# A change to a kernel

A Trainium2 kernel in Tile. Each change is traced through the code before it is run; then its result is given, and at the end why.

## The inputs

From the reference program:

~~~python
kernel_name = 'mk_perceiver_d2_seqx_r2_9aad09'
~~~

The reference program's inputs, by name, type and shape:

~~~text
x: float32 [16, 64, 512]
ctx_512: float32 [16, 1601, 256]
L0_xattn_Wq: float32 [512, 512]
L0_xattn_bq: float32 [512]
L0_xattn_Wk: float32 [256, 512]
L0_xattn_bk: float32 [512]
L0_xattn_Wv: float32 [256, 512]
L0_xattn_bv: float32 [512]
L0_xattn_Wo: float32 [512, 512]
L0_xattn_bo: float32 [512]
L0_attn_W_logA: float32 [16, 1, 32]
L0_attn_b_logA: float32 [16, 1]
L0_attn_W_XBC: float32 [16, 160, 32]
L0_attn_b_XBC: float32 [16, 160]
L0_attn_W_gate: float32 [16, 32, 32]
L0_attn_b_gate: float32 [16, 32]
L0_attn_W_out: float32 [512, 512]
L0_attn_b_out: float32 [512]
L0_ffn_router_w: float32 [16, 512]
L0_ffn_router_b: float32 [16]
L0_ffn_w1: float32 [2048, 512]
L0_ffn_b1: float32 [2048]
L0_ffn_w2: float32 [512, 2048]
L0_ffn_b2: float32 [512]
L1_xattn_Wq: float32 [512, 512]
L1_xattn_bq: float32 [512]
L1_xattn_Wk: float32 [256, 512]
L1_xattn_bk: float32 [512]
L1_xattn_Wv: float32 [256, 512]
L1_xattn_bv: float32 [512]
L1_attn_Wq: float32 [512, 64]
L1_attn_Wk: float32 [512, 64]
L1_attn_Wv: float32 [512, 512]
L1_ffn_w_gate: float32 [1536, 512]
L1_ffn_w_up: float32 [1536, 512]
L1_ffn_w_down: float32 [512, 1536]
~~~

## The kernel

This version passes the check below. Parts that the changes do not touch are left out, as marked.

~~~python
import math
from contextlib import ExitStack
import concourse.bass as bass
import concourse.tile as tile
from concourse import mybir
from concourse._compat import with_exitstack
from concourse.masks import make_identity
F32 = mybir.dt.float32
AF = mybir.ActivationFunctionType
ALU = mybir.AluOpType
AX = mybir.AxisListType
PSUM = bass.MemoryType.PSUM
P = 128
B, LQ, D = 16, 64, 512
NT = B * LQ
G = NT // P
LK, CD = 1601, 256
KC = (LK + P - 1) // P
FULL = (KC - 1) * P
KQ = ((0, 401), (401, 400), (801, 400), (1201, 400))
KB = ((0, 512), (512, 512), (1024, 512), (1536, 65))
NBLK, TOPK = 16, 4
FI = 1536
FC = FI // P
LN_EPS = 1e-5
NEG = -1.0e30
NORM0 = {18: (0,), 19: (1,), 20: (2,), 21: (3,), 27: (4,), 28: (5,)}
NPREP = 31
RND = 12582912.0
QMAX = 32767.0
C_BQ0, C_BK0, C_BB, C_BC, C_BG, C_B1, C_BQ1, C_BK1, NCOL = 0, 4, 8, 16, 24, 28, 44, 48, 52
R_BV0, R_BO0, R_BX, R_BOUT, R_B2, R_BV1, R_BA, R_RB, NROW = (
    0, 512, 1024, 1536, 2048, 2560, 3072, 3088, 3104)
def nkeys(c):
    return min(P, LK - c * P)
@with_exitstack
def perceiver_kernel(ctx: ExitStack, tc: tile.TileContext, x_d, ctxT_d, ctx_d, cols_d, rows_d,
# ... lines 38 to 41 left out
    def pool(stack, name, bufs=1, side="left", **kw):
        return stack.enter_context(
            tc.tile_pool(name=name, bufs=bufs, side=side, reuse_waits="tile", **kw))
    def mm(out, lhsT, rhs, start=True, stop=True):
        pe.matmul(out, lhsT=lhsT, rhs=rhs, start=start, stop=stop)
    turn = [0]
    def evac(out, in_):
        turn[0] += 1
        if turn[0] % 2:
            v.tensor_copy(out, in_)
        else:
            s.copy(out, in_)
    const = pool(ctx, "const")
    small = pool(ctx, "small", bufs=4)
    x = const.tile([P, G, D], F32, name="x", tag="x")
    cols = const.tile([P, NCOL], F32, name="cols", tag="cols")
    nc.sync.dma_start(out=cols, in_=cols_d)
    ident = const.tile([P, P], F32, name="ident", tag="ident")
    make_identity(nc, ident)
    eps = const.tile([P, 1], F32, name="eps", tag="eps")
    gp.memset(eps, LN_EPS)
    def col(at, n=1):
        return cols[:, at:at + n]
# ... lines 65 to 67 left out
    def load_w(name, src):
        n = src.shape[1]
        t = wpool.tile([P, n], F32, name=name, tag="w", padded_shape=[P, 2080])
        nc.sync.dma_start(out=t, in_=src)
        return t
    wkv0 = wpool.tile([P, 2048], F32, name="wkv0", tag="w", padded_shape=[P, 2080])
    nc.sync.dma_start(out=wkv0[:, :1024], in_=wkv0_d[:, :1024])
    rows = rpool.tile([P, NROW], F32, name="rows", tag="rows")
    def row(at, n=D):
        return rows[:, at:at + n]
    xnT = const.tile([P, 4, NT], F32, name="xnT", tag="xnT")
    lnp = pool(ctx, "lnp", bufs=2)
    st = const.tile([P, G, 6], F32, name="st", tag="st")
    mv = const.tile([P, G, 2], F32, name="mv", tag="mv")
    rstd = const.tile([P, G], F32, name="rstd", tag="rstd")
    def free(ins):
        return ins
    def ln_stats(g, pin=free):
        pin(v.bn_stats(st[:, g, :], x[:, g, :]))
        pin(v.bn_aggr(mv[:, g, :], st[:, g, :]))
    def ln_scale(g0, g1, pin=free):
        pin(s.activation(rstd[:, g0:g1], mv[:, g0:g1, 1], AF.Sqrt, bias=eps))
        pin(v.reciprocal(rstd[:, g0:g1], rstd[:, g0:g1]))
    def ln_norm(g, pin=free, xn=None):
        if xn is None:
            xn = lnp.tile([P, D], F32, name="xn", tag="xn")
        pin(v.tensor_scalar(xn, x[:, g, :], mv[:, g, 0:1], rstd[:, g:g + 1],
                            ALU.subtract, ALU.mult))
        return xn
    def ln_transpose(g, xn, ps_pool, pin=free, dst=None, seen=None):
        ps = ps_pool.tile([P, 4, P], F32, name="ps", tag="mm")
        for c in range(4):
            pin(pe.transpose(ps[:, c, :], xn[:, c * P:(c + 1) * P], ident))
        dst = xnT if dst is None else dst
        pin(s.copy(dst[:, :, g * P:(g + 1) * P], ps))
        if seen is not None:
            seen(g, ps)
    def ln_out(g, ps_pool, **kw):
        ln_transpose(g, ln_norm(g), ps_pool, **kw)
    def add_rows(bias, g0=0, g1=G):
        for g in range(g0, g1):
            gp.tensor_tensor(x[:, g, :], x[:, g, :], bias, ALU.add)
    dram = pool(ctx, "dram", space=bass.MemoryType.DRAM)
    grid = [dram.tile([P, 512], F32, name=f"grid{n}", tag=f"grid{n}") for n in range(3 * FC)]
# ... lines 112 to 116 left out
    def piece_load(n, prep):
        w = prep.tile([P, 16, 32], F32, name="w", tag="wraw")
        raw[n] = (w, prep.tile([P, 16], F32, name="wsc", tag="wsc"),
                  prep.tile([P, 16], F32, name="winv", tag="winv"))
        nc.sync.dma_start(out=w, in_=pieces[n].rearrange("p (b i) -> p b i", b=16))
    def piece_scale(n, pin=free):
        w, sc, inv = raw[n]
        pin(v.tensor_reduce(sc, w, AX.X, ALU.max, apply_absolute_value=True))
        pin(v.tensor_scalar(sc, sc, 1.0 / 7.0, 1e-12, ALU.mult, ALU.max))
        pin(v.reciprocal(inv, sc))
        pin(gp.tensor_tensor(w, w, inv.unsqueeze(2).to_broadcast([P, 16, 32]), ALU.mult))
    def piece_round(n, pin=free):
        w = raw[n][0]
        pin(v.tensor_scalar(w, w, RND, RND, ALU.add, ALU.subtract))
    def piece_store(n, pin=free):
        w, sc, inv = raw.pop(n)
        pin(gp.tensor_tensor(w, w, sc.unsqueeze(2).to_broadcast([P, 16, 32]), ALU.mult))
        nc.sync.dma_start(out=grid[n], in_=w.rearrange("p b i -> p (b i)"))
    with ExitStack() as st1:
# ... lines 136 to 139 left out
        def load_ctx(b):
            ctxT[b] = ctxp.tile([P, 2, LK], F32, name="ctxT", tag="ctxT")
            nc.sync.dma_start(out=ctxT[b], in_=ctxT_d[b].rearrange("(c p) k -> p c k", p=P))
        ones = qop.tile([P, P], F32, name="ones", tag="ones")
# ... lines 144 to 147 left out
        pin = tc.keep_in_program_order
        def pmm(out, lhsT, rhs, start=True, stop=True):
            pin(pe.matmul(out, lhsT=lhsT, rhs=rhs, start=start, stop=stop))
        kts, vts, sts, first, rms, nms, accs, avs = {}, {}, {}, {}, {}, {}, {}, {}
        def k_proj(u, i, z):
            b, c = u // 2, 2 * (u % 2) + i
            o, n = KQ[z]
            if z == 0:
                kts[u, i] = ktp.tile([P, LK], F32, name="kt", tag="kt")
            ps = ps_mm.tile([P, 512], F32, name="ps", tag="mm")
            for d in range(2):
                pmm(ps[:, :n], wkv0[:, 0, d, c * P:(c + 1) * P], ctxT[b][:, d, o:o + n],
                    d == 0, d == 1)
            pin(s.activation(kts[u, i][:, o:o + n], ps[:, :n], AF.Identity, bias=col(C_BK0 + c)))
        def v_proj(u, k):
            n = nkeys(k)
            b, e = u // 2, 256 * (u % 2)
            t = vts[u, k] = vp.tile([P, 256], F32, name="vt", tag="vt")
            ps = ps_mm.tile([P, 256], F32, name="ps", tag="mm")
            for i in range(2):
                pmm(ps[:n, :], ctxT[b][:, i, k * P:k * P + n], wkv0[:, 1, i, e:e + 256],
                    i == 0, i == 1)
            pin(v.tensor_tensor(t[:n, :], ps[:n, :], row(R_BV0 + e, 256)[:n, :], ALU.add))
        def flat(u):
            return sts[u]
        def by_head(t):
            return t.rearrange("p (r i j q) -> p r j i q", r=2, i=2, j=2)
        def scores(u, g):
            ks = range(4 * g, 4 * g + 4)
            last = KC - 1
            if g == 0:
                sts[u] = stp.tile([P, KC, 512], F32, name="st", tag="st")
            st = sts[u]
            sc = [ps_sc.tile([P, 4, 2 * P], F32, name="sc", tag=f"sc{r}") for r in range(2)]
            def one_chunk(out, k):
                n = nkeys(k)
                for i in range(2):
                    for r in range(2):
                        rows_ = slice(64 * r, 64 * r + 64)
                        pmm(out[r][:n, i * P:(i + 1) * P],
                            kts[u, i][rows_, k * P:k * P + n], qds[u % 2][rows_, i, :])
            for k in ks:
                one_chunk([sc[r][:, k - ks[0], :] for r in range(2)], k)
            if last == ks[-1] + 1:
                tail = [ps_mx.tile([P, 2 * P], F32, name="scl", tag="mx"),
                        ps_mm.tile([P, 2 * P], F32, name="scl", tag="mm")]
                one_chunk(tail, last)
            def keep(r):
                pin(s.copy(st[:, ks[0]:ks[-1] + 1, r * 256:(r + 1) * 256], sc[r]))
# ... lines 197 to 212 left out
        def diagonal(u):
            b, c = u // 2, 2 * (u % 2)
            for j in range(4):
                r = slice(32 * j, 32 * j + 32)
                pin(gp.tensor_copy(qds[u % 2][r, :, (j % 2) * LQ:(j % 2 + 1) * LQ],
                                   qo[r, c:c + 2, b * LQ:(b + 1) * LQ]))
        def first_max(u, r):
            if r == 0:
                rms[u] = mxp.tile([P, 2, 512], F32, name="rm", tag="rm")
            half = slice(r * 256, (r + 1) * 256)
            pin(v.tensor_tensor(rms[u][:, :, half], sts[u][:, 0:2, half], first[u][r][:, 2:4, :],
                                ALU.max))
        def last_max(u):
            k = KC - 1
            m = nkeys(k)
            pin(v.tensor_tensor(rms[u][:m, 0], rms[u][:m, 0], sts[u][:m, k, :], ALU.max))
            pin(v.tensor_tensor(rms[u][:, 0], rms[u][:, 0], rms[u][:, 1], ALU.max))
        def maxima(u):
            ps = ps_mx.tile([P, 4, P], F32, name="mt", tag="mx")
            for j in range(4):
                pin(pe.transpose(ps[:, j, :], rms[u][:, 0, j * P:(j + 1) * P], ident))
            nms[u] = mxp.tile([P, 4], F32, name="nm", tag="nm", bufs=2)
            pin(v.tensor_reduce(nms[u], ps, AX.X, ALU.max, negate=True))
        def shift(u):
            nb = ps_mx.tile([P, 4, P], F32, name="nb", tag="mx")
            for j in range(4):
                pin(pe.transpose(nb[:, j, :], nms[u][:, j:j + 1].to_broadcast([P, P]), ident))
            nb = nb.rearrange("p j e -> p (j e)")
            f = flat(u)
            for k in range(0, KC, 2):
                n = min(2, KC - k)
                m = nkeys(k + n - 1)
                pin(v.tensor_tensor(f[:m, k:k + n, :], f[:m, k:k + n, :],
                                    nb[:m].unsqueeze(1).to_broadcast([m, n, 512]), ALU.add))
        def exps(u, k):
# ... lines 248 to 253 left out
            if k == 2:
                accs[u] = mxp.tile([P, 2, 512], F32, name="acc", tag="acc")
                pin(gp.tensor_tensor(accs[u], f[:, 0:2, :], f[:, 2:4, :], ALU.add))
            elif 2 < k and n == 2:
                pin(gp.tensor_tensor(accs[u], accs[u], f[:, k:k + 2, :], ALU.add))
            elif n == 1:
                pin(gp.tensor_tensor(accs[u][:m, 0], accs[u][:m, 0], f[:m, k, :], ALU.add))
        def attend(u, i):
            st = sts[u]
            if i == 0:
                avs[u] = ps_av.tile([P, 2, 2, LQ], F32, name="av", tag="av")
            for k in range(KC):
                n = nkeys(k)
                for j in range(4):
                    e = (4 * i + j) * 32
                    pmm(avs[u][32 * j:32 * j + 32, 0, i, :], vts[u, k][:n, e:e + 32],
                        by_head(st[:n, k, :])[:, j // 2, j % 2, i, :], k == 0, k == KC - 1)
        def attend_chunk(u, k):
            st = sts[u]
            n = nkeys(k)
            if k == 0:
                t = ps_sc.tile([P, 2, 512], F32, name="av", tag="sc0")
                avs[u] = [t[:, 0, 0:LQ], t[:, 1, 0:LQ],
                          ps_sc.tile([P, 2, LQ], F32, name="av", tag="sc1")]
            for i in range(2):
                for j in range(4):
                    e = (4 * i + j) * 32
                    pmm(avs[u][i][32 * j:32 * j + 32, :], vts[u, k][:n, e:e + 32],
                        by_head(st[:n, k, :])[:, j // 2, j % 2, i, :], k == 0, k == KC - 1)
            for j in range(4):
                pmm(avs[u][2][32 * j:32 * j + 32, :, :], ones[:n, 0:32],
                    by_head(st[:n, k, :])[:, j // 2, j % 2, :, :], k == 0, k == KC - 1)
        def sum_up(u, t):
            for j in range(4):
                pmm(avs[u][32 * j:32 * j + 32, 1, :, :], ones[:, 0:32],
                    by_head(t)[:, j // 2, j % 2, :, :])
        def divide(u):
            b, hf = u // 2, u % 2
            rs = mxp.tile([P, 2, LQ], F32, name="rs", tag="rs")
            pin(v.reciprocal(rs, avs[u][:, 1]))
            pin(v.tensor_tensor(qo[:, 2 * hf:2 * hf + 2, b * LQ:(b + 1) * LQ], avs[u][:, 0], rs,
                                ALU.mult))
        def project(g, *between):
            po = ps_mm.tile([P, 512], F32, name="ps", tag="mm")
            for i in range(4):
                pmm(po, qo[:, i, g * P:(g + 1) * P], wo0[:, i, :], i == 0, i == 3)
                if i < len(between):
                    between[i]()
            pin(v.tensor_tensor(x[:, g, :], x[:, g, :], po, ALU.add))
        U = 2 * B
        ctxT[0] = ctxp.tile([P, 2, LK], F32, name="ctxT", tag="ctxT")
        for z, (o, n) in enumerate(KQ):
            nc.sync.dma_start(out=ctxT[0][:, :, o:o + n], in_=ctxT_d[0, :, o:o + n].rearrange(
                "(c p) k -> p c k", p=P))
# ... lines 308 to 318 left out
        with ExitStack() as stq:
            xtp = pool(stq, "xtp0")
            psq = pool(stq, "psq0", bufs=4, space=PSUM)
            xn0 = xtp.tile([P, 4, NT], F32, name="xn0", tag="xn0")
# ... lines 323 to 325 left out
            for g in range(G):
                ln_out(g, psq, dst=xn0)
            for h in range(2):
                for e in range(4):
                    ps = psq.tile([P, 512], F32, name="ps", tag="mm")
# ... lines 331 to 333 left out
                    v.tensor_scalar(qo[:, e, h * 512:(h + 1) * 512], ps, col(C_BQ0 + e),
                                    1.0 / math.sqrt(32), ALU.add, ALU.mult)
        wo0 = wpool.tile([P, 4, D], F32, name="wo0", tag="w", padded_shape=[P, 4, 520])
        for m in range(4):
# ... lines 338 to 346 left out
        qds = [mxp.tile([P, 2, P], F32, name="qd", tag=f"qd{i}") for i in range(2)]
# ... lines 348 to 352 left out
        for u in range(U + 1):
            old, new = u >= 1, u < U
            k_at = iter(range(0, KC, 2))
            def next_exps(n):
                for _ in range(n if old else 0):
                    exps(u - 1, next(k_at))
            def next_k(i, z):
                if old and new:
                    k_proj(u, i, z)
            def next_v(*ks):
                for k in ks:
                    v_proj(u, k)
# ... lines 365 to 368 left out
            if u < G:
                pin(gp.tensor_tensor(x[:, u, :], x[:, u, :], row(R_BO0), ALU.add))
            normed = [(g, ln_norm(g, pin)) for g in NORM0.get(u, ())]
            next_k(0, 0)
            if old and new:
                maxima(u - 1)
            next_k(0, 1)
            if not new:
                project(G - 2, lambda: maxima(u - 1), lambda: shift(u - 1))
                divide(u - 2)
                for k in range(0, KC, 2):
# ... lines 380 to 383 left out
                rs = mxp.tile([P, 2, LQ], F32, name="rs", tag="rs")
                pin(v.reciprocal(rs, avs[u - 1][2]))
                for i in range(2):
                    pin(v.tensor_tensor(qo[:, 2 * hf + i, b * LQ:(b + 1) * LQ], avs[u - 1][i],
                                        rs[:, i], ALU.mult))
                break
            if old:
# ... lines 391 to 394 left out
            for g, xn in normed:
                ln_transpose(g, xn, ps_mm, pin)
            next_k(0, 3)
            for z in range(4):
                next_k(1, z)
                next_exps((1, 1, 0, 2)[z])
            if old and u <= NPREP:
                piece_round(u - 1, pin)
            next_v(0, 1)
# ... lines 404 to 410 left out
            g = (u - 2) // 4
            if u >= 2 and (u - 2) % 4 == 3 and g < G - 2:
                project(g)
                ln_stats(g, pin)
                if g in (3, 5):
                    ln_scale(0 if g == 3 else 4, g + 1, pin)
            scores(u, 1)
            if old:
# ... lines 419 to 423 left out
            if u < NPREP:
                piece_scale(u, pin)
            if old and u <= NPREP:
                piece_store(u - 1, pin)
            scores(u, 2)
# ... lines 429 to 433 left out
            next_v(12)
            if u % 2 and u // 2 + 2 < B:
                load_ctx(u // 2 + 2)
        ln_stats(G - 2)
# ... lines 438 to 444 left out
    w1 = w1p.tile([P, 4, 2048], F32, name="w1", tag="w1")
    nc.sync.dma_start(out=w1, in_=w1_d.rearrange("p (c f) -> p c f", c=4))
    rw = w1p.tile([P, 4, NBLK], F32, name="rw", tag="rw")
    nc.sync.dma_start(out=rw, in_=rw_d.rearrange("p (c f) -> p c f", c=4))
    before = w1p.tile([P, NBLK, NBLK], F32, name="before", tag="before")
# ... lines 450 to 452 left out
    rwz = w1p.tile([P, 4, 32], F32, name="rwz", tag="rwz")
    gp.memset(rwz, 0.0)
    gp.tensor_copy(rwz[:, :, :NBLK], rw)
    four = w1p.tile([P, 32], F32, name="four", tag="four")
    v.tensor_reduce(four, ident.rearrange("p (c i) -> p i c", c=4), AX.X, ALU.add)
    with ExitStack() as st2:
        big = pool(st2, "big2")
        upto = big.tile([P, LQ], F32, name="upto", tag="upto")
        later = big.tile([P, P], F32, name="later", tag="later")
        gp.memset(upto, 1.0)
        gp.memset(later, 1.0)
        for at in (0, 64):
# ... lines 465 to 469 left out
        wXA = big.tile([P, 4, 132], F32, name="wXA", tag="wXA")
        nc.sync.dma_start(out=wXA[:, :, 0:128],
                          in_=wm_d[:, 0:512].rearrange("p (c e) -> p c e", c=4))
        nc.sync.dma_start(out=wXA[:, :, 128:132],
                          in_=wm_d[:, 2048:2064].rearrange("p (c e) -> p c e", c=4))
        wB = wm[:, 512:1024].rearrange("p (c e) -> p c e", c=4)
        wC = wm[:, 1024:1536].rearrange("p (c e) -> p c e", c=4)
        wG = wm[:, 1536:2048].rearrange("p (c e) -> p c e", c=4)
        gT = big.tile([P, 4, NT], F32, name="gT", tag="gT")
        X = big.tile([P, G, D], F32, name="X", tag="X")
        la = big.tile([P, G, 16], F32, name="la", tag="la")
        bcp = pool(st2, "bcp")
        tmp = pool(st2, "tmp2", bufs=2)
        ps2 = pool(st2, "ps2", bufs=2, space=PSUM)
        pw2 = pool(st2, "pw2", bufs=3, space=PSUM)
        def wide(name):
            return pw2.tile([P, 2, 512], F32, name=name, tag="wide")
        def make_x(g):
            t = slice(g * P, (g + 1) * P)
            ps = wide("pxa")
            for c in range(4):
                mm(ps[:, c // 2, (c % 2) * 132:(c % 2) * 132 + 132], xnT[:, c, t], wXA[:, c, :])
            pv = ps[:, :, 0:264].rearrange("p h (c e) -> p h c e", c=2)
            xb = tmp.tile([P, D], F32, name="xb", tag="xb")
            v.tensor_tensor(xb.rearrange("p (h c e) -> p h c e", h=2, c=2), pv[:, :, :, 0:128],
                            row(R_BX).rearrange("p (h c e) -> p h c e", h=2, c=2), ALU.add)
            s.activation(X[:, g, :], xb, AF.Silu)
            v.tensor_tensor(la[:, g, :].rearrange("p (h c e) -> p h c e", h=2, c=2),
                            pv[:, :, :, 128:132],
                            row(R_BA, 16).rearrange("p (h c e) -> p h c e", h=2, c=2), ALU.add)
        def make_gate(h):
            t = slice(h * 512, (h + 1) * 512)
            for c in range(4):
                ps = ps2.tile([P, 512], F32, name="ps", tag="mm")
                mm(ps, wG[:, c, :], xnT[:, c, t])
                v.tensor_scalar(gT[:, c, t], ps, col(C_BG + c), None, ALU.add)
        bcs = {}
        def make_bc(h):
            BT = bcp.tile([P, 8, 512], F32, name="BT", tag="BT")
            CT = bcp.tile([P, 8, 512], F32, name="CT", tag="CT")
            bcs[h] = BT, CT
            t = slice(h * 512, (h + 1) * 512)
            for c in range(4):
                for t_, w_, b_ in ((BT, wB, C_BB), (CT, wC, C_BC)):
                    ps = wide("pbc")
                    for r in range(2):
                        k = slice(64 * r, 64 * r + 64)
                        mm(ps[:, r, :], w_[k, c, :], xnT[k, c, t])
                    for r in range(2):
                        pair = 2 * c + r
                        pin(s.activation(t_[:, pair, :], ps[:, r, :], AF.Silu,
                                         bias=col(b_ + pair)))
        shape = [P, 2, 8, LQ]
        upto4 = upto.unsqueeze(1).unsqueeze(1).to_broadcast(shape)
        def decay(g):
            lah = la[:, g, :].rearrange("p (m r) -> p r m", r=2).unsqueeze(3).to_broadcast(shape)
            rt = tmp.tile(shape, F32, name="rt", tag="rt")
            gp.tensor_tensor(rt, upto4, lah, ALU.mult)
            pd = wide("pd")
            for r in range(2):
                mm(pd[:, r, :], later, rt[:, r].rearrange("p m i -> p (m i)"))
            return pd
        def mixing(g, pd):
            BT, CT = bcs[g // 4]
            pg = wide("pg")
            for m in range(8):
                for r in range(2):
                    k = slice(64 * r, 64 * r + 64)
                    for b in range(2):
                        at = (g % 4) * P + 64 * b
                        mm(pg[64 * b:64 * b + 64, r, m * LQ:(m + 1) * LQ],
                           BT[k, m, at:at + LQ], CT[k, m, at:at + LQ])
            ea = tmp.tile(shape, F32, name="ea", tag="ea")
            s.activation(ea.rearrange("p r m i -> p r (m i)"), pd, AF.Exp)
            mt = tmp.tile(shape, F32, name="mt", tag="mt")
            v.tensor_tensor(mt, pg.rearrange("p r (m i) -> p r m i", m=8), upto4, ALU.mult)
            v.tensor_tensor(mt, mt, ea, ALU.mult)
            return mt
        def gated(g, mt):
            py = wide("py")
            pv = py[:, :, 0:256].rearrange("p b (c i) -> p b c i", c=4)
            for c in range(4):
                for b in range(2):
                    k = slice(64 * b, 64 * b + 64)
                    for j in range(4):
                        head = 4 * c + j
                        mm(pv[32 * j:32 * j + 32, b, c, :], X[k, g, head * 32:head * 32 + 32],
                           mt[k, head % 2, head // 2, :])
            gv = gT[:, :, g * P:(g + 1) * P].rearrange("p c (b i) -> p b c i", b=2)
            v.tensor_tensor(gv, gv, pv, ALU.mult)
        def mixed(g):
            po = ps2.tile([P, 512], F32, name="ps", tag="mm")
            for c in range(4):
                mm(po, gT[:, c, g * P:(g + 1) * P], wout[:, c, :], c == 0, c == 3)
            v.tensor_tensor(x[:, g, :], x[:, g, :], po, ALU.add)
            if g != G - 2:
                ln_stats(g)
        for g in range(4):
            make_x(g)
        make_gate(0)
        make_bc(0)
        ln_out(G - 2, ps2)
        ln_out(G - 1, ps2)
        add_rows(row(R_BOUT))
        for g in range(4, G):
            make_x(g)
        make_gate(1)
        mt, xn = None, None
        for g in range(G):
            if g == 4:
                make_bc(1)
            pd = decay(g)
            if g == 1:
                new = mixing(g, pd)
            if g:
                gated(g - 1, mt)
            if g >= 2:
                ln_scale(g - 2, g - 1, pin)
                xn = ln_norm(g - 2)
            mt = new if g == 1 else mixing(g, pd)
            if g:
                mixed(g - 1)
            if g >= 2:
                ln_transpose(g - 2, xn, ps2)
        gated(G - 1, mt)
        ln_stats(G - 2)
        mixed(G - 1)
        ln_scale(G - 2, G - 1)
        ln_out(G - 2, ps2)
        ln_scale(G - 1, G)
    cT, cN, ctxt, ctxn = {}, {}, {}, {}
    def load_T(g):
        for b in (2 * g, 2 * g + 1) if g < G else ():
            cT[b] = ctxt[g % 2].tile([P, 2, LK], F32, name="cT", tag="cT")
            pin(nc.sync.dma_start(out=cT[b], in_=ctxT_d[b].rearrange("(c p) k -> p c k", p=P)))
    def load_N(g):
        for b in (2 * g, 2 * g + 1) if g < G else ():
            cN[b] = ctxn[g % 2].tile([P, KC, CD], F32, name="cN", tag="cN")
            pin(nc.sync.dma_start(out=cN[b][:, :KC - 1, :],
                                  in_=ctx_d[b, :FULL].rearrange("(p k) c -> p k c", k=KC - 1)))
            pin(nc.sync.dma_start(out=cN[b][:LK - FULL, KC - 1, :], in_=ctx_d[b, FULL:]))
    with ExitStack() as st3:
        big = pool(st3, "big3")
        w2, hT = [], []
        for i in range(4):
            w2.append(big.tile([P, 4, D], F32, name="w2", tag=f"w2{i}"))
            hT.append(big.tile([P, 4, 512], F32, name="hT", tag=f"hT{i}"))
# ... lines 617 to 620 left out
        bias = const.tile([P, 3], F32, name="bias", tag="bias")
        sums = const.tile([P, G + 1], F32, name="sums", tag="sums")
        wb = row(R_BV0)
        kept = dram.tile([NBLK, NT], F32, name="kept", tag="kept")
        st3a = st3.enter_context(ExitStack())
        mkp = pool(st3a, "mkp", bufs=3)
        masks = {}
        tmp = pool(st3a, "tmp3", bufs=2)
        psr = pool(st3, "psr", bufs=2, space=PSUM)
        ps3 = pool(st3, "ps3", bufs=6, space=PSUM)
        prep = pool(st3a, "prep", bufs=2)
        todo = list(range(NPREP, 3 * FC))
        lg = tmp.tile([P, G, NBLK], F32, name="lg", tag="lg", bufs=1)
        def route(q):
            pr = psr.tile([P, 512], F32, name="pr", tag="pr")
            for c in range(4):
                mm(pr[32 * c:32 * c + 32, :], rwz[:, c, :], xnT[:, c, q * 512:(q + 1) * 512])
            lp = tmp.tile([P, 512], F32, name="lp", tag="xn")
            s.copy(lp, pr)
            pr = psr.tile([P, 4, NBLK], F32, name="pl", tag="pr")
            for k in range(4):
                mm(pr[:, k, :], lp[:, k * P:(k + 1) * P], four[:, :NBLK])
            v.tensor_tensor(lg[:, 4 * q:4 * q + 4, :], pr,
                            row(R_RB, NBLK).unsqueeze(1).to_broadcast([P, 4, NBLK]), ALU.add)
            l4 = lg[:, 4 * q:4 * q + 4, :]
            shape = [P, 4, NBLK, NBLK]
            li = l4.unsqueeze(3).to_broadcast(shape)
            lj = l4.unsqueeze(2).to_broadcast(shape)
            gt = tmp.tile(shape, F32, name="gt", tag="gt", bufs=1)
            eq = tmp.tile(shape, F32, name="eq", tag="eq", bufs=1)
            v.tensor_tensor(gt, lj, li, ALU.is_gt)
            v.tensor_tensor(eq, lj, li, ALU.is_equal)
            v.tensor_tensor(eq, eq, before.unsqueeze(1).to_broadcast(shape), ALU.mult)
            v.tensor_tensor(gt, gt, eq, ALU.add)
            rank = tmp.tile([P, 4, NBLK], F32, name="rank", tag="rank", bufs=1)
            v.tensor_reduce(rank, gt, AX.X, ALU.add)
            v.tensor_scalar(rank, rank, TOPK - 0.5, None, ALU.is_lt)
            pr = psr.tile([NBLK, 4, P], F32, name="pt", tag="pr")
            for i in range(4):
                pe.transpose(pr[:, i, :], rank[:, i, :], ident)
            keepT = tmp.tile([NBLK, 512], F32, name="keepT", tag="keepT", bufs=1)
            s.copy(keepT, pr.rearrange("p a b -> p (a b)"))
            nc.sync.dma_start(out=kept[:, q * 512:(q + 1) * 512],
                              in_=keepT)
        def load_mask(n):
            q, i = divmod(n, NBLK)
            if q < 2:
                masks[n] = mkp.tile([P, 2, 512], F32, name="mk", tag="mk")
                nc.sync.dma_start(
                    out=masks[n],
                    in_=kept[i:i + 2, q * 512:(q + 1) * 512].partition_broadcast(P))
        wkT = wkv1[:, 0:1024].rearrange("p (c e) -> p c e", c=4)
        wv1 = wkv1[:, 1024:2048].rearrange("p (c e) -> p c e", c=2)
        W = wq1[:, :, 0:CD]
        def fold_weights():
            wqT = [tmp.tile([P, 2, D], F32, name="wqT", tag=n, bufs=1) for n in ("gt", "eq")]
            def part(e):
                return wqT[e // 2][:, e % 2, :]
            for e in range(4):
                ps = ps3.tile([P, 4, P], F32, name="ps", tag="mm")
                for c in range(4):
                    pe.transpose(ps[:, c, :], wq1[:, c, e * P:(e + 1) * P], ident)
                evac(part(e), ps.rearrange("p c d -> p (c d)"))
            ps = ps3.tile([P, D], F32, name="ps", tag="mm")
# ... lines 685 to 688 left out
            for h in range(2):
                ps = ps3.tile([P, 2, CD], F32, name="ps", tag="mm")
# ... lines 691 to 696 left out
        def bias_part(i):
            if i == 0:
                pbs.append(ps3.tile([P, 3], F32, name="pb", tag="mm"))
            for e in range(4):
                mm(pbs[0][:, i:i + 1],
                   wkT[:, e, i * P:(i + 1) * P] if i < 2
                   else col(C_BK1 + e).to_broadcast([P, P]), col(C_BQ1 + e), e == 0, e == 3)
            if i == 2:
                v.tensor_copy(bias, pbs[0])
        pbs = []
        route(0)
        for n in range(0, 6, 2):
            load_mask(n)
        def bias_product(g, pin=free):
            xw = lnp.tile([P, D], F32, name="xw", tag="xn")
            gp.tensor_tensor(xw, x[:, g, :], wb, ALU.mult)
            pin(v.tensor_reduce(sums[:, g:g + 1], xw, AX.X, ALU.add))
        for q in range(2):
            t = slice(q * 512, (q + 1) * 512)
            for i in range(NBLK):
                ps = ps3.tile([P, 512], F32, name="ps", tag="mm")
                for c in range(4):
                    mm(ps, w1[:, c, i * P:(i + 1) * P], xnT[:, c, t], c == 0, c == 3)
                h = hT[i // 4][:, i % 4, :]
                s.activation(h, ps, AF.Relu, bias=col(C_B1 + i))
                v.tensor_tensor(h, h, masks[16 * q + i - i % 2][:, i % 2, :],
                                ALU.mult)
                if i % 2:
                    load_mask(16 * q + i + 5)
                if q and i % 2 == 0 and 2 <= i < 10:
                    ln_out(i // 2 - 1, ps3)
                if q and i % 2 and 2 <= i < 8:
                    bias_part(i // 2 - 1)
                if not q and i == 1:
                    ln_out(G - 1, ps3)
                    add_rows(row(R_B2))
                if not q and i == 3:
                    route(1)
                if not q and 2 <= i < 2 + len(todo):
                    piece_load(todo[i - 2], prep)
                if not q and 3 <= i < 3 + len(todo):
                    piece_scale(todo[i - 3])
                if not q and 4 <= i < 4 + len(todo):
                    piece_round(todo[i - 4])
                    piece_store(todo[i - 4])
# ... lines 742 to 748 left out
            def down(i, k, po):
                mm(po, hT[i // 4][:, i % 4, k * P:(k + 1) * P], w2[i // 4][:, i % 4, :],
                   i == 0, i == NBLK - 1)
            if q == 0:
                for k in range(4):
                    po = ps3.tile([P, 512], F32, name="ps", tag="mm")
# ... lines 755 to 758 left out
            else:
                pos = [ps3.tile([P, 512], F32, name="ps", tag="mm") for k in range(4)]
# ... lines 761 to 771 left out
    with ExitStack() as st4:
# ... lines 773 to 777 left out
        qtT = qp.tile([P, 2, NT], F32, name="qtT", tag="qtT")
        qbk = qp.tile([P, G], F32, name="qbk", tag="qbk")
        def folded_q(h):
            t = slice(h * 512, (h + 1) * 512)
            for c2 in range(2):
                ps = ps_mm.tile([P, 512], F32, name="ps", tag="mm")
                for c in range(4):
                    pmm(ps, W[:, c, c2 * P:(c2 + 1) * P], xnT[:, c, t], c == 0, c == 3)
                s.activation(qtT[:, c2, t], ps, AF.Identity, bias=bias[:, c2:c2 + 1])
        ep4 = pool(st4, "ep4", bufs=2)
# ... lines 788 to 792 left out
        def q_bk(h):
            t = slice(4 * h, 4 * h + 4)
            v.tensor_scalar(qbk[:, t], mv[:, t, 0], sums[:, G:], None, ALU.mult)
            v.tensor_tensor(qbk[:, t], sums[:, t], qbk[:, t], ALU.subtract)
            v.tensor_tensor(qbk[:, t], qbk[:, t], rstd[:, t], ALU.mult)
            v.tensor_scalar(qbk[:, t], qbk[:, t], bias[:, 2:3], None, ALU.add)
        def scores4(g, turns={}, xns=None):
            sc = ps_sc.tile([P, 4 * 512], F32, name="sc", tag="sc")
            for i, (o, n) in enumerate(KB):
                for c in range(2):
                    for r in range(2):
                        b = 2 * g + r
                        pmm(sc[64 * r:64 * r + 64, o:o + n], qtT[:, c, b * LQ:(b + 1) * LQ],
                            cT[b][:, c, o:o + n], c == 0, c == 1)
                for k in turns.get(i, ()):
                    ln_transpose(k, xns[k - 4], ps_mm, pin)
            top = small.tile([P, 1], F32, name="top", tag="top")
            pin(v.tensor_reduce(top, sc[:, :LK], AX.X, ALU.max))
            sh = small.tile([P, 1], F32, name="sh", tag="sh")
            pin(v.tensor_tensor(top, top, qbk[:, g:g + 1], ALU.add))
            pin(v.tensor_tensor(sh, qbk[:, g:g + 1], top, ALU.subtract))
            es4[g] = ep4.tile([P, LK], F32, name="es", tag="es")
            sm4[g] = small.tile([P, 2], F32, name="sm", tag="sm")
# ... lines 816 to 820 left out
        def transpose4(g):
            at = at4[g] = atp4.tile([P, KC, P], F32, name="at", tag="at")
            for k0 in range(0, KC, 4):
                ks = range(k0, min(k0 + 4, KC))
                ps = ps_mm.tile([P, 4, P], F32, name="ps", tag="mm")
                for k in ks:
                    n = nkeys(k)
                    pin(pe.transpose(ps[:n, k - k0, :], es4[g][:, k * P:k * P + n], ident))
                n = nkeys(ks[-1]) if len(ks) == 1 else P
                s.copy(at[:n, k0:k0 + len(ks), :], ps[:n, :len(ks), :])
        def attend4(g):
            u = ps_av.tile([P, CD], F32, name="u", tag="u")
            for k in range(KC):
                n = nkeys(k)
                for r in range(2):
                    pmm(u[64 * r:64 * r + 64, :], at4[g][:n, k, 64 * r:64 * r + 64],
                        cN[2 * g + r][:n, k, :], k == 0, k == KC - 1)
            rs = small.tile([P, 1], F32, name="rs1", tag="rs1")
            v.tensor_tensor(rs, sm4[g][:, 0:1], sm4[g][:, 1:2], ALU.add)
            v.reciprocal(rs, rs)
            us4[g] = ep4.tile([P, CD], F32, name="us", tag="us", bufs=1)
            v.tensor_scalar(us4[g], u, rs, None, ALU.mult)
        def turn4(g):
            ps = ps_mm.tile([P, 2, P], F32, name="ps", tag="mm")
            for c in range(2):
                pin(pe.transpose(ps[:, c, :], us4[g][:, c * P:(c + 1) * P], ident))
            us4[g] = ep4.tile([P, 2, P], F32, name="uT", tag="uT", bufs=1)
            s.copy(us4[g], ps)
        def output4(g):
            po = ps_mm.tile([P, 512], F32, name="ps", tag="mm")
            for c in range(2):
                pmm(po, us4[g][:, c, :], wv1[:, c, :], c == 0, c == 1)
            v.tensor_tensor(x[:, g, :], x[:, g, :], po, ALU.add)
            ln_stats(g)
# ... lines 855 to 857 left out
        xns = atp4.tile([P, KC, P], F32, name="at", tag="at").rearrange("p k r -> p (k r)")
        xns = [ln_norm(4), ln_norm(5),
               *(ln_norm(6 + k, xn=xns[:, k * D:(k + 1) * D]) for k in range(2))]
        scores4(0, {1: (4, 5), 2: (6, 7)}, xns)
        load_T(2)
        folded_q(1)
# ... lines 864 to 868 left out
        for g in range(G):
# ... lines 870 to 881 left out
            if g >= 4:
                ln_out(g - 4, ps_mm, pin=pin)
        ln_scale(4, 7)
        turn4(G - 1)
        output4(G - 1)
        for g in (4, 5, 6):
            ln_out(g, ps_mm, pin=pin)
        ln_scale(G - 1, G)
    early.close()
    mx = const.tile([P, 5, 24], F32, name="mx", tag="mx")
    def absmax(i, k, in_):
        axis = AX.XY if len(in_.shape) == 3 else AX.X
        v.tensor_reduce(mx[:, i, k:k + 1], in_, axis, ALU.max, apply_absolute_value=True)
    wug = pool(ctx, "wug", side="right", bufs=2)
    wst = pool(ctx, "wst", side="right", bufs=4)
    wgT = wug.tile([P, 4, FI], F32, name="wgT", tag="wf")
    wuT = wug.tile([P, 4, FI], F32, name="wuT", tag="wf")
    def transposed_grid(n, dst, ps_pool, evac=evac):
        w = wst.tile([P, 512], F32, name="w", tag="wraw")
        nc.sync.dma_start(out=w, in_=grid[n])
        ps = ps_pool.tile([P, 4, P], F32, name="psw", tag="psw")
        for c in range(4):
            pe.transpose(ps[:, c, :], w[:, c * P:(c + 1) * P], ident)
        evac(dst, ps)
    with ExitStack() as st5:
        big = pool(st5, "big5")
        wqk = big.tile([P, 4, P], F32, name="wqk", tag="wqk")
        nc.sync.dma_start(out=wqk, in_=wqk_d.rearrange("p (c e) -> p c e", c=4))
        wv2 = big.tile([P, 4, D], F32, name="wv2", tag="wv2")
        nc.sync.dma_start(out=wv2, in_=wv2_d.rearrange("p (c e) -> p c e", c=4))
        mask5 = big.tile([P, P], F32, name="mask5", tag="mask5")
# ... lines 913 to 916 left out
        QT = big.tile([64, NT], F32, name="QT", tag="QT")
        KT = big.tile([64, NT], F32, name="KT", tag="KT")
        V = big.tile([P, G, D], F32, name="V", tag="V")
# ... lines 920 to 922 left out
        jobs = [(i * FC + f, dst[:, :, f * P:(f + 1) * P])
                for i, dst in enumerate((wgT, wuT)) for f in range(FC)]
        def next_jobs(n):
            for _ in range(n):
                transposed_grid(*jobs.pop(0), psw)
        eT5, rs5 = {}, {}
        def scores5(h):
            t = slice(h * 512, (h + 1) * 512)
            ps = ps5.tile([P, 512], F32, name="ps", tag="mm")
            for c in range(4):
                mm(ps, wqk[:, c, :], xnT[:, c, t], c == 0, c == 3)
            v.tensor_copy(QT[:, t], ps[0:64, :])
            s.copy(KT[:, t], ps[64:128, :])
            sc = ps5.tile([P, 4, P], F32, name="sc", tag="mm")
# ... lines 937 to 939 left out
            sm = tmp.tile([P, 4, P], F32, name="sm5", tag="sm5")
            v.tensor_tensor(sm, sc, mask5.unsqueeze(1).to_broadcast([P, 4, P]), ALU.add)
            nm = small.tile([P, 4], F32, name="nm5", tag="nm5")
            v.tensor_reduce(nm, sm, AX.X, ALU.max, negate=True)
            v.tensor_scalar(nm, nm, 0.125, None, ALU.mult)
            den = small.tile([P, 4], F32, name="den", tag="den")
            for k in range(4):
                s.activation(sm[:, k, :], sm[:, k, :], AF.Exp, bias=nm[:, k:k + 1], scale=0.125,
                             accum_out=den[:, k:k + 1])
            rs5[h] = small.tile([P, 4], F32, name="rs5", tag="rs5")
            v.reciprocal(rs5[h], den)
            return sm
        def turn5(h, sm):
            ps = ps5.tile([P, 4, P], F32, name="ps", tag="mm")
            for k in range(4):
                pe.transpose(ps[:, k, :], sm[:, k, :], ident)
            eT5[h] = tmp.tile([P, 4, P], F32, name="eT", tag="eT")
            evac(eT5[h], ps)
        def values5(*gs):
            for g in gs:
                ps = ps5.tile([P, 512], F32, name="ps", tag="mm")
                for c in range(4):
                    mm(ps, xnT[:, c, g * P:(g + 1) * P], wv2[:, c, :], c == 0, c == 3)
                evac(V[:, g, :], ps)
                next_jobs(2)
        def attend5(*gs):
            for g in gs:
                h, k = divmod(g, 4)
                po = ps5.tile([P, 512], F32, name="ps", tag="mm")
                mm(po, eT5[h][:, k, :], V[:, g, :])
                v.scalar_tensor_tensor(x[:, g, :], po, rs5[h][:, k:k + 1], x[:, g, :], ALU.mult,
                                       ALU.add)
                ln_stats(g)
        def norm6(g, ps_pool):
            ln_out(g, ps_pool, seen=lambda g, ps: absmax(0, g, ps))
        sm = scores5(0)
        values5(0, 1)
# ... lines 977 to 998 left out
    with ExitStack() as st6:
        big = pool(st6, "big6")
        gate = big.tile([P, FC, NT], F32, name="gate", tag="gate")
        up = big.tile([P, FC, NT], F32, name="up", tag="up")
        rnd = big.tile([P, 1], F32, name="rnd", tag="rnd")
        neg = big.tile([P, 1], F32, name="neg", tag="neg")
# ... lines 1005 to 1008 left out
        def grid_of(i, n, unit=None):
            m = small.tile([P, 1], F32, name="qm", tag="qm")
            v.tensor_reduce(m, mx[:, i, :n], AX.X, ALU.max)
            pm = psc.tile([P, P], F32, name="pm", tag="pm")
            pe.transpose(pm, m.to_broadcast([P, P]), ident)
            a = small.tile([P, 1], F32, name="qa", tag="qa")
            v.tensor_reduce(a, pm, AX.X, ALU.max)
            st = small.tile([P, 1], F32, name="qs", tag=f"qs{i}", bufs=1)
            inv = small.tile([P, 1], F32, name="qi", tag=f"qi{i}", bufs=1)
# ... lines 1018 to 1024 left out
        with ExitStack() as sta:
# ... lines 1026 to 1037 left out
            def products(i, w_, dst, f):
                for h in range(2):
                    ps = ps6.tile([P, 512], F32, name="ps", tag="mm")
                    for c in range(4):
                        mm(ps, w_[:, c, f * P:(f + 1) * P],
                           xnT[:, c, h * 512:(h + 1) * 512], c == 0, c == 3)
                    s.copy(dst[:, f, h * 512:(h + 1) * 512], ps)
                    absmax(i, 2 * f + h, ps)
            def silu(f):
                gt = gate[:, f, :]
                s.activation(gt, gt, AF.Identity, bias=rnd, scale=ig)
                v.tensor_scalar(gt, gt, RND, None, ALU.subtract)
                sm = tmp.tile([P, NT], F32, name="sm", tag="sm")
                s.activation(sm, gt, AF.Sigmoid, scale=sg)
                v.tensor_scalar(sm, sm, 65535.0 / 65536.0, RND / 65536.0, ALU.min, ALU.add)
                v.scalar_tensor_tensor(gt, sm, RND / 65536.0, gt, ALU.subtract, ALU.mult)
                absmax(3, f, gt)
            def down_weights(f, ps_pool, evac):
                o, k = divmod(f, 3)
                transposed_grid(2 * FC + f, wdT[:, 4 * k:4 * k + 4, o * P:(o + 1) * P], ps_pool,
                                evac)
# ... lines 1059 to 1061 left out
            wdT = wug.tile([P, FC, D], F32, name="wdT", tag="wf")
# ... lines 1063 to 1074 left out
            both = small.tile([P, 1], F32, name="both", tag="both")
# ... lines 1076 to 1092 left out
        def result(g, po):
            ot = tmp.tile([P, D], F32, name="ot", tag="ot")
            v.scalar_tensor_tensor(ot, po, so, x[:, g, :], ALU.mult, ALU.add)
            nc.sync.dma_start(out=out_d[g * P:(g + 1) * P, :], in_=ot)
        pos = [pd6.tile([P, D], F32, name="po", tag="po") for _ in range(G - 1)]
# ... lines 1098 to 1103 left out
        last = psc.tile([P, D], F32, name="po", tag="pm")
# ... lines 1105 to 1109 left out
def _layouts(a):
    import numpy as np
    def rows_p(w):
        n = w.shape[0] // P
        return w.reshape(n, P, -1).transpose(1, 0, 2).reshape(P, -1)
    def cols_p(b):
        return b.reshape(-1, P).T
    def pairs_p(b):
        return b.reshape(8, P).T
    W = a["L0_attn_W_XBC"]
    bX = a["L0_attn_b_XBC"]
    def block_diagonal(w, width):
        out = np.zeros((4, 32, 4, width), w.dtype)
        o = w.shape[1]
        for j in range(4):
            at = (j * o) % width
            out[j, :, :, at:at + o] = w[j::4].transpose(2, 0, 1)
        return out.reshape(P, 4 * width)
# ... lines 1128 to 1162 left out
def kernel(**inputs):
# ... lines 1164 to 1170 left out
    for name, a in _layouts({k: _np.asarray(t) for k, t in inputs.items()}).items():
        arrays[f"in_{name}_dram"] = a
        args.append(nc.dram_tensor(f"in_{name}_dram", a.shape, _mybir.dt.from_np(a.dtype),
                                   kind="ExternalInput").ap())
    args.append(nc.dram_tensor("out_0_dram", (NT, D), F32, kind="ExternalOutput").ap())
# ... lines 1176 to 1180 left out
~~~

## The check

Each version is built for the chip and then run in the instruction-level simulator with its race detector on. The run must end, and the outputs must be finite and agree with the reference within bounds. A version can fail by a data race, a semaphore race, a deadlock, NaN or inf, wrong values, a read of memory that it has not written, or a refusal by the build. The simulator fills memory that was never written with NaN and refuses most reads of bytes that still belong to an earlier tile. Tile gives a tile its slot at its first write; tiles of one tag take their slots in the order in which the code first writes them, while other ready work may be reordered; a deadlock over slots is found when the kernel is built. The race detector takes semaphore waits and drains, with what follows from them, as order. Queue order serves between TensorE's matmuls and transposes, except in the row-tile case below; on another engine it does not order a compute instruction's write after an earlier compute instruction's read, whatever the distance. It also counts as data races, when nothing orders them, two engines on one PSUM bank and 32-partition quadrant, reads included; two matmuls from different row tiles of one tiling mode into one bank and quadrant; and two Pool instructions in which different Q7 cores both read or both write the same 16 partitions, the cores being counted from each operand's start partition. A wait on an engine's compute instruction covers its earlier compute instructions. Most reads of SBUF or PSUM bytes last written under another tensor's name are refused, padding included.

## Change 1, to the kernel above

~~~diff
--- before.py
+++ after.py
@@ -631,12 +631,13 @@
         prep = pool(st3a, "prep", bufs=2)
         todo = list(range(NPREP, 3 * FC))
         lg = tmp.tile([P, G, NBLK], F32, name="lg", tag="lg", bufs=1)
-        def route(q):
+        def route(q, mm=mm, pin=free):
             pr = psr.tile([P, 512], F32, name="pr", tag="pr")
             for c in range(4):
                 mm(pr[32 * c:32 * c + 32, :], rwz[:, c, :], xnT[:, c, q * 512:(q + 1) * 512])
             lp = tmp.tile([P, 512], F32, name="lp", tag="xn")
             s.copy(lp, pr)
+            yield
             pr = psr.tile([P, 4, NBLK], F32, name="pl", tag="pr")
             for k in range(4):
                 mm(pr[:, k, :], lp[:, k * P:(k + 1) * P], four[:, :NBLK])
@@ -655,9 +656,10 @@
             rank = tmp.tile([P, 4, NBLK], F32, name="rank", tag="rank", bufs=1)
             v.tensor_reduce(rank, gt, AX.X, ALU.add)
             v.tensor_scalar(rank, rank, TOPK - 0.5, None, ALU.is_lt)
+            yield
             pr = psr.tile([NBLK, 4, P], F32, name="pt", tag="pr")
             for i in range(4):
-                pe.transpose(pr[:, i, :], rank[:, i, :], ident)
+                pin(pe.transpose(pr[:, i, :], rank[:, i, :], ident))
             keepT = tmp.tile([NBLK, 512], F32, name="keepT", tag="keepT", bufs=1)
             s.copy(keepT, pr.rearrange("p a b -> p (a b)"))
             nc.sync.dma_start(out=kept[:, q * 512:(q + 1) * 512],
@@ -704,9 +706,14 @@
             if i == 2:
                 v.tensor_copy(bias, pbs[0])
         pbs = []
-        route(0)
-        for n in range(0, 6, 2):
-            load_mask(n)
+        PT = 6
+        first = route(0, pmm, pin)
+        next(first)
+        def masked(q, i):
+            h = hT[i // 4][:, i % 4, :]
+            v.tensor_tensor(h, h, masks[16 * q + i - i % 2][:, i % 2, :], ALU.mult)
+            if i % 2:
+                load_mask(16 * q + i + 5)
         def bias_product(g, pin=free):
             xw = lnp.tile([P, D], F32, name="xw", tag="xn")
             gp.tensor_tensor(xw, x[:, g, :], wb, ALU.mult)
@@ -716,13 +723,20 @@
             for i in range(NBLK):
                 ps = ps3.tile([P, 512], F32, name="ps", tag="mm")
                 for c in range(4):
-                    mm(ps, w1[:, c, i * P:(i + 1) * P], xnT[:, c, t], c == 0, c == 3)
+                    (mm if q or i > PT else pmm)(ps, w1[:, c, i * P:(i + 1) * P], xnT[:, c, t],
+                                                 c == 0, c == 3)
                 h = hT[i // 4][:, i % 4, :]
                 s.activation(h, ps, AF.Relu, bias=col(C_B1 + i))
-                v.tensor_tensor(h, h, masks[16 * q + i - i % 2][:, i % 2, :],
-                                ALU.mult)
-                if i % 2:
-                    load_mask(16 * q + i + 5)
+                if q or i > PT:
+                    masked(q, i)
+                elif i == PT:
+                    next(first, None)
+                    for n in range(0, 6, 2):
+                        load_mask(n)
+                    for k in range(PT + 1):
+                        masked(q, k)
+                elif i == 1:
+                    next(first)
                 if q and i % 2 == 0 and 2 <= i < 10:
                     ln_out(i // 2 - 1, ps3)
                 if q and i % 2 and 2 <= i < 8:
@@ -731,7 +745,8 @@
                     ln_out(G - 1, ps3)
                     add_rows(row(R_B2))
                 if not q and i == 3:
-                    route(1)
+                    for _ in route(1):
+                        pass
                 if not q and 2 <= i < 2 + len(todo):
                     piece_load(todo[i - 2], prep)
                 if not q and 3 <= i < 3 + len(todo):
~~~

### Trace

1. The diff, hunk by hunk.
 - `route(q, mm=mm, pin=free)` becomes a generator. Its first part holds the four `rwz` matmuls into a `psr` tile, then `s.copy(lp, pr)`, then `yield`.
 - A second `yield` follows the `rank` threshold. The transposes into `pt` are wrapped in `pin`, followed by `keepT` and the DMA to `kept`.
 - The call `route(0)` and its three `load_mask` calls go. In their place stand `PT = 6`, `first = route(0, pmm, pin)`, one `next(first)` and a helper `masked(q, i)`.
 - In the `i` loop the `w1` matmuls are pinned for q=0, i≤6. The mask multiply is deferred to i=6, and `next(first)` runs at i=1 and again at i=6.
 - `route(1)` at i=3 is drained in one go by `for _ in route(1): pass`.
 - Tags touched: `pr` in `psr` (bufs=2), `xn`, `gt`, `eq`, `rank` and `keepT` in `tmp` (the last four with bufs=1), `mk` (bufs=3) and `mm` in `ps3` (bufs=6).

2. Names first. `pmm` and `pin` are bound inside `with ExitStack() as st1`, which is no function scope, so both still exist here. `first` was a dict that `first_max` reads through its closure. The printed calls on it belong to the attention loop over `u`, which has been traced by then, so rebinding it to a generator harms nothing printed. Inside `route`, the parameter `mm` takes `pmm` for q=0 and the plain function for q=1. In `masked`, `h` is local, and the loop variable of the same name is not disturbed.

3. The code order of `route(0)` and `route(1)`, by hand:
 - before the loop: route 0 part 1 writes pr tile A and `lp`.
 - i=0: pinned matmuls and Relu.
 - i=1: route 0 part 2 writes pr tile B (`pl`), `lg`, `gt`, `eq` and `rank` (call it R0). Then come `ln_out(G - 1, ps3)` and `add_rows`.
 - i=2: `piece_load`.
 - i=3: all of route 1. It writes pr tile C (`pr`), `lp`, pr tile D (`pl`), `gt`, `eq`, `rank` (R1), pr tile E (`pt`), `keepT` and the DMA.
 - i=6: route 0 part 3 writes pr tile F (`pt`) by transposing R0, then `keepT` and the DMA, then `load_mask(0)`, `(2)` and `(4)`.
 In the version before, all of route 0 preceded all of route 1. Now route 1 lies wholly between parts 2 and 3 of route 0.

4. Is the first matmul operand ready for route 0? `rwz` and `four` are written before `st2`, and `xnT` columns 0..511 are written in `st2` by `ln_transpose`. The move adds no missing write.

5. Do the masks for q=0 still exist when read? `masked(0, 0)` runs after the three loads, with `masks[0]`, `masks[2]` and `masks[4]` in three slots. `masked(0,1)` ends with `load_mask(6)`, whose slot is freed by the reads at k=0,1. `masked(0,6)` reads `masks[6]`, loaded at k=1. From i=7 on, `masked(0,7)` reads `masks[6]` and loads n=12; masks 8 and 10 were loaded at k=3 and k=5. At i=15 `load_mask(20)` belongs to q=1, whose `kept` columns come from route 1. Each read has its load, so the mask tiles are consistent.

6. Does deferring the multiplies strain `ps3`? The Relu reads `ps` into `hT`, which is not rotated. The PSUM tile is therefore released after `s.activation`, with or without its mask. Six `ps3` banks and two `psr` banks make eight, as before.

7. Tag `gt`/`eq`, bufs=1. Route 0's pair is last read by the `tensor_reduce` into R0, in part 2, before i=3. Route 1 can take those slots. `lp`, tag `xn`, bufs=2, is last read in part 2 as well. Tile C takes A's slot after `s.copy(lp, pr)`, and D takes B's after the `lg` add. Route 1 proceeds to its `rank`.

8. Tag `rank`, bufs=1: does R1 get a slot? `rank = tmp.tile([P, 4, NBLK], F32, name="rank", tag="rank", bufs=1)` has one slot, held by R0. R0 is released only after all its accessors, and the last ones are the four `pin(pe.transpose(pr[:, i, :], rank[:, i, :], ident))` of part 3, traced at i=6. So `v.tensor_reduce(rank, gt, AX.X, ALU.add)` of route 1, the first write of R1, must wait for the transposes into tile F. A blocked vector instruction can be passed over while other ready work goes on.

9. Can the transposes into F go ahead of route 1, then? F is `psr.tile([NBLK, 4, P], F32, name="pt", tag="pr")`, the same tag as E. Tiles of one tag are first written in the order in which the code writes them. The order for `pr` is A, B, C, D, E, F, since E is written at i=3 and F at i=6. F's first write therefore waits until E's first write has been scheduled.

10. What does E's first write need? It is `pe.transpose(pr[:, 0, :], rank[:, 0, :], ident)` of route 1, which reads R1. R1 must be written first, and by step 8 that waits for R0's release. The chain closes:
 - F's first write comes after E's first write (tag `pr`);
 - E's first write comes after R1's write (data);
 - R1's write comes after R0's release (tag `rank`, one slot);
 - R0's release comes after the transposes into F (last readers of R0).
 No other schedule escapes it, because each link is data, the single slot, or tag order. The two slots of `psr` do not help, as the order rule binds before the number of free slots does.

11. Could a stale overwrite occur instead, R1 landing over R0 and giving wrong masks? No, the slot is withheld until R0's readers are done, so the outcome is a stall rather than bad values.

12. `keepT`, bufs=1: in code order route 1's is first, then route 0's. Both sit behind the same cycle and add no separate fault. The left-out `fold_weights` lines reuse `gt` and `eq` later and do not bear on it.

13. Weighing: names, masks, PSUM space and operand legality close. The interleaving of route 1 between the second and third parts of route 0 makes a four-link cycle over `rank` and `pr`, present on every schedule and met while the kernel is built, before any simulated run. The forecast is a slot deadlock reported by the build.

Verdict before the run: it deadlocks (chance of passing: 5 in 100).

### Result

The version deadlocked.

~~~text
DeadlockException: Deadlock detected!
Tile rank_12603 (needed by I-12604, InstTensorReduce from kernel.py::657) is waiting for a slot of tag 'rank' (without tag= or offset=, a tile's tag is its name) of pool 'tmp3' (bufs=1); all of that tag's slots are held by rank_12549.
If the tiles on a line above must be live at the same time, raise bufs= for their tag or give some of them another tag.
  line 1191, in kernel: with _tile.TileContext(nc) as tc:
~~~

## Trying a fix

Step 10 found it: rank_12603 is R1 at I-12604, waiting for the only slot, held by rank_12549, which is R0. A repair has to trace `route(1)` after part 3 of route 0. Two `rank` slots would still leave route 0's `pt` behind route 1 by tag order.

~~~diff
--- before.py
+++ after.py
@@ -745,5 +745,5 @@
                     ln_out(G - 1, ps3)
                     add_rows(row(R_B2))
-                if not q and i == 3:
+                if not q and i == PT + 1:
                     for _ in route(1):
                         pass
~~~

At i=7 the transposes that read R0 precede both R1 and route 1's three `pr` tiles, so the cycle over `rank` and `pr` is gone. The first mask from route 1 is number 16, loaded at i=11, still later. No tile or byte is added, and `keepT` now follows route order. The risk is a left-out use of `gt`, `eq` or `psr` between i=3 and i=7, or a later pinned order that the deadlock hid; both look unlikely. Chance of passing: 85 in 100.

The patched version passed the check.

The patched version passed, so its outputs agree with the reference within bounds; it was not run on a chip. It cures the fault by program order alone, and keeps the split `route`, the deferred masks and `PT`. It gives up route 1's start at i=3. "A repair has to trace `route(1)` after part 3" is too strong: a second `rank` slot would also remove the one-slot link, though no run tested that.

## Why change 1 failed

The deciding rule is that a tile of a one-slot tag keeps its slot until its last reader, and that reader cannot come early if it first writes a tile whose tag other code writes before it. The tag order is the check's stated rule; `bufs=1` and the order of the calls are the code's. The message prints only the `rank` side, so the `pr` side rests on that rule. Before the change, `route(0)` ran to its end before `route(1)` was traced.

On a chip. The build stops while the instructions are being ordered, so no program exists and nothing reaches a chip.

The trace in hindsight. The forecast was right, and by the right cause. Steps 8 to 10 decided it: one `rank` slot, readers held back to i=6, and `pr` first writes in code order.

Step 7 is false in "Route 0's pair is last read by the `tensor_reduce` into R0": only `gt` is. `eq` is last read by `v.tensor_tensor(gt, gt, eq, ALU.add)`, one instruction earlier; the conclusion stands.

Step 5 recounts correctly: k=1, 3, 5 load masks 6, 8, 10, i=7 loads 12 and i=15 loads 20. The patched version keeps the split, the pinned matmuls and the deferred masks, so its pass bears out steps 2, 5 and 6.

The deadlock agrees with step 11: the build stalls and nothing is overwritten.

Step 12 calls the `fold_weights` lines that reuse `gt` and `eq` left out, but the `wqT` tiles with those tags and the `evac` that writes them are printed; only some of its other lines and its call are not. Step 2 speaks of printed calls on `first`, but the page prints only its use inside `first_max`, and no call of `first_max`. Neither slip touches the verdict. No second fault showed.

To carry over. When a helper is split so that another call of it can run between its parts, check each `bufs=1` tile live across the split: there is a cycle if its last readers first write a tile of a tag that the intervening call writes earlier in the code, and that earlier write needs the held slot, directly or through its data.
